# A change to a kernel

A Trainium2 kernel in raw Bass for eight cores. Each change is traced through the code before it is run; then its result is given, and at the end why.

## The inputs

The reference program's inputs, by name, type and shape, before any split over the cores:

~~~text
dense_ctx: float32 [512, 16]
ids: int32 [512, 39]
tbl_0: float32 [125000, 16]
tbl_1: float32 [1000, 16]
tbl_2: float32 [125000, 16]
tbl_3: float32 [125000, 16]
tbl_4: float32 [125000, 16]
tbl_5: float32 [125000, 16]
tbl_6: float32 [1250, 16]
tbl_7: float32 [1250, 16]
tbl_8: float32 [12500, 16]
tbl_9: float32 [1250, 16]
tbl_10: float32 [1000, 16]
tbl_11: float32 [12500, 16]
tbl_12: float32 [125000, 16]
tbl_13: float32 [125000, 16]
tbl_14: float32 [1000, 16]
tbl_15: float32 [1250, 16]
tbl_16: float32 [12500, 16]
tbl_17: float32 [1000, 16]
tbl_18: float32 [125000, 16]
tbl_19: float32 [12500, 16]
tbl_20: float32 [125000, 16]
tbl_21: float32 [125000, 16]
tbl_22: float32 [125000, 16]
tbl_23: float32 [125000, 16]
tbl_24: float32 [1000, 16]
tbl_25: float32 [125000, 16]
tbl_26: float32 [1000, 16]
tbl_27: float32 [12500, 16]
tbl_28: float32 [125000, 16]
tbl_29: float32 [12500, 16]
tbl_30: float32 [1250, 16]
tbl_31: float32 [1250, 16]
tbl_32: float32 [1000, 16]
tbl_33: float32 [1250, 16]
tbl_34: float32 [1250, 16]
tbl_35: float32 [12500, 16]
tbl_36: float32 [1250, 16]
tbl_37: float32 [12500, 16]
tbl_38: float32 [1250, 16]
W_top1: float32 [400, 512]
b_top1: float32 [512]
W_top2: float32 [512, 256]
b_top2: float32 [256]
W_top3: float32 [256, 1]
L0_rec_W0: float32 [128, 1521]
L0_rec_b0: float32 [128]
L0_rec_W1: float32 [128, 4992]
L0_rec_b1: float32 [128]
L0_rec_W2: float32 [128, 4992]
L0_rec_b2: float32 [128]
~~~

## The kernel

This version passes the check below.

~~~python
from contextlib import ExitStack
import numpy as np
import concourse.bass as bass
from concourse import mybir
ALU = mybir.AluOpType
ACT = mybir.ActivationFunctionType
AX_X = mybir.AxisListType.X
F32 = mybir.dt.float32
F32R = mybir.dt.float32r
I32 = mybir.dt.int32
CORES = 8
P = 128
BANK = 512
BATCH, F, D = 512, 39, 16
H = 128
B = BATCH // CORES
TILE_B = P // D
TILES = B // TILE_B
SINGLES = 2
GATHERS = 3
GATHER_F = F // GATHERS
ROWS = TILE_B * GATHER_F
NGATHER = TILES * GATHERS
SPREAD_GROUPS = [(2, 5), (5, TILES)]
def spread_group_of(t):
    return [a <= t < b for a, b in SPREAD_GROUPS].index(True)
NDELTA = (F + 1) // 2
PAIRS = NDELTA * F
CHUNK_DELTAS = P // F
PAIR_ROWS = CHUNK_DELTAS * F
PAIR_CHUNKS = -(-NDELTA // CHUNK_DELTAS)
PAD_PAIRS = PAIR_CHUNKS * PAIR_ROWS
QUAD_PARTS = [[(0, 2), (2, 4), (4, PAIR_CHUNKS)], [(0, 4), (4, PAIR_CHUNKS)]]
WRAPPED = F + NDELTA - 1
WRAPPED_ROWS = F + PAIR_CHUNKS * CHUNK_DELTAS - 1
WRAPPED_F = WRAPPED_ROWS - F - GATHER_F
JC = BANK // H
CHUNKS = -(-F // JC)
FIELDS = [list(range(c * JC, min(F, c * JC + JC))) for c in range(CHUNKS)]
VBANKS = 5
V_AT, SIDE_AT, QUAD_AT = [2, 3, 0, 1, 6], 4, [7, 5]
LAST_G2_AT, STRIPS = 2, 4
STRIP_B = TILE_B // STRIPS
STRIP = P // STRIPS
ACT_CHUNKS = [[1, 3, 5, 7, 9]] + [[2, 5, 8]] * 2 + [[1, 4, 6, 8]] * 4 + [[0, 2, 4]]
DVE_CHUNKS = [[c for c in range(CHUNKS) if c not in a] for a in ACT_CHUNKS]
NPROD = max(len(a) for a in ACT_CHUNKS)
G2_FIRST = 12
G2_FIELDS = [(0, G2_FIRST), (G2_FIRST, F + 1)]
FE = F + 1
K_TOP = 3
N1, N2 = 512, 256
M1, M2 = N1 // P, N2 // P
WIDE = 96
QUARTER = 32
QUARTERS = P // QUARTER
HALF_B = QUARTER
HALF_T = HALF_B // TILE_B
COL_B0, COL_B2, COL_BT1 = 0, 1, 2
COL_BT2 = COL_BT1 + M1
COL_WT3 = COL_BT2 + M2
NCOLS = COL_WT3 + M2
CONST_IDENT, CONST_TILE = 0, P
CONST_BSEL = CONST_TILE + TILE_B
CONST_JSEL = CONST_BSEL + TILE_B
CONST_FOLD = CONST_JSEL + GATHER_F
NCONST = CONST_FOLD + HALF_B
X0_AT = (PAIR_CHUNKS - QUAD_PARTS[1][0][1]) * P
SIDE_X1, SIDE_G2 = 0, P
SPREAD_EMB_AT = 0
PAIR_PRODUCTS_AT = 3
TURN_AT = 4
TURN_OUT_AT = 5
FORM_AT = {(0, 1): 1, (1, 0): 2, (2, 0): 3, (2, 7): 4, (3, 5): 5, (4, 3): 6, (5, 3): 7}
FIRST_AT = {(1, 1): 2, (2, 1): 3, (2, 8): 4, (3, 6): 5, (4, 4): 6, (5, 4): 7}
PRODUCTS_AT = {(1, 2): 2, (2, 2): 3, (2, 9): 4, (3, 8): 5, (4, 6): 6, (5, 6): 7}
G2_AT = {(2, 1): 0, (3, 1): 1, (4, 1): 2, (4, 9): 3, (5, 9): 4, (6, 9): 5, (7, 7): 6}
Z1_AT = 5
W2_AT = {6: (0, 2), 7: (4, 6, 8)}
LAYER0_FROM = [6, 5, 5] + [2] * (TILES - 3)
LAYER0_PARTS = [range(0, 3), range(3, 5), range(5, 7)]
SPREAD_IN = {3: 0, 6: 1}
Z3_TILE, Z3_AT = 6, 4
W1_AHEAD = [2] * 4 + [4] * (CHUNKS - 4)
LO_FIRST = 4
B1_AT = 4
WARM = [16, 4, 1, 0]
GATHER_STEPS = [9, 13, 17, 21, NGATHER]
def parts_done(t, n):
    return sum(len(QUAD_PARTS[u]) for u in range(t)) + n
def x0_done(t):
    return 2 * min(t, SINGLES) + max(t - SINGLES, 0) + 1
def dve_chunk(t, c):
    return c in DVE_CHUNKS[t]
def sums_done(t, c):
    before = sum(len(FIELDS[x]) for u in range(t) for x in DVE_CHUNKS[u])
    return before + sum(len(FIELDS[x]) for x in DVE_CHUNKS[t] if x <= c)
def muls_done(t, k):
    before = sum(len(FIELDS[x]) for u in range(t) for x in ACT_CHUNKS[u])
    return before + sum(len(FIELDS[x]) for x in ACT_CHUNKS[t][:k + 1])
def partials_done(t, i):
    return sum(len(ACT_CHUNKS[u]) + 1 for u in range(t)) + i
def build_program():
    return bass.Bass("TRN2", target_bir_lowering=False)
def bass_dlrm(nc, table, index, consts, cols, w0, b1, w1, w2, dense, wt1_h, wt1_d, wt2_h, y):
    ctx = ExitStack()
    with ctx:
        def sb(name, shape, dt=F32):
            return ctx.enter_context(nc.sbuf_tensor(name, shape, dt))
        def sem(name):
            return ctx.enter_context(nc.semaphore(name))
        index_raw = sb("index_raw", [ROWS, 2, NGATHER], I32)
        row_of = sb("row_of", [ROWS, NGATHER], I32)
        const_sb = sb("const_sb", [P, NCONST])
        col_sb = sb("col_sb", [P, NCOLS])
        ident = const_sb[:, CONST_IDENT:CONST_IDENT + P]
        tile_mask = const_sb[:, CONST_TILE:CONST_TILE + TILE_B]
        sample_mask = const_sb[0:ROWS, CONST_BSEL:CONST_BSEL + TILE_B]
        parts_fold = const_sb[:, CONST_FOLD:CONST_FOLD + HALF_B]
        field_select = const_sb[0:ROWS, CONST_JSEL:CONST_JSEL + GATHER_F]
        b1_row = sb("b1_row", [P, H])
        emb = sb("emb", [ROWS, NGATHER, D])
        emb_spread = sb("emb_spread", [ROWS, SINGLES, GATHERS, TILE_B, D])
        x0 = sb("x0", [P, TILES, WRAPPED])
        spread = sb("spread", [P, TILES, TILE_B, FE])
        quad_t = sb("quad_t", [P, 2, PAD_PAIRS])
        quad = sb("quad", [PAIR_ROWS, 2, PAIR_CHUNKS * P])
        w0_raw = sb("w0_raw", [PAIR_ROWS, 2, PAIR_CHUNKS * H])
        x0_rows = nc.dram_tensor("x0_rows", (TILES - SINGLES, WRAPPED_ROWS, P), F32, kind="Internal").ap()
        pair_second = w0_raw
        choose = sb("choose", [F, CHUNK_DELTAS, F])
        w0_sum = sb("w0_sum", [PAIR_ROWS, PAIR_CHUNKS * H])
        w_raw = sb("w_raw", [P, F * H])
        w1_hi = sb("w1_hi", [P, F * H], F32R)
        w1_lo = sb("w1_lo", [P, F * H], F32R)
        w2_sb = sb("w2_sb", [P, F * H])
        x1_hi = sb("x1_hi", [P, TILES, P], F32R)
        x1_lo = sb("x1_lo", [P, TILES, P], F32R)
        acc = sb("acc", [P, 2, 2 * H])
        prod = sb("prod", [P, 2, NPROD, JC * H])
        partial = sb("partial", [P, 2, JC * H])
        x2 = sb("x2", [P, 2, H])
        g2_flat = sb("g2_flat", [P, F * B + WIDE])
        g2_sb = g2_flat[:, 0:FE * B].rearrange("p (j b) -> p j b", b=B)
        z2 = g2_flat[:, F * B:F * B + WIDE]
        b0_x16 = sb("b0_x16", [P, 1])
        b2_x16 = sb("b2_x16", [P, 1])
        z1_raw = sb("z1_raw", [P, B])
        z1 = sb("z1", [P, WIDE])
        z3_parts = sb("z3_parts", [P, 2, H])
        z3 = sb("z3", [P, WIDE])
        dense_sb = sb("dense_sb", [D, WIDE])
        wt1 = sb("wt1", [P, K_TOP, N1])
        wt1_dense = sb("wt1_dense", [D, N1])
        wt2 = sb("wt2", [P, M1, N2])
        h1 = sb("h1", [P, M1, WIDE])
        h2 = sb("h2", [P, M2, WIDE])
        y_row = sb("y_row", [1, B])
        ps = ctx.enter_context(nc.psum_tensor("ps", [P, 8, BANK], F32))
        side = ps[:, SIDE_AT, :]
        quad_ps = [ps[:, at, :] for at in QUAD_AT]
        def v(g):
            return ps[:, V_AT[g % VBANKS], :]
        x0_ps = quad_ps[1][:, X0_AT:X0_AT + F]
        def quad_part_ps(t, a, b):
            half = QUAD_PARTS[1][0][1]
            if t == 0 and a < QUAD_PARTS[0][0][1]:
                return v(1)[0:PAIR_ROWS, a * P:b * P]
            if a < half:
                return quad_ps[0][0:PAIR_ROWS, a * P:b * P]
            return quad_ps[1][0:PAIR_ROWS, (a - half) * P:(b - half) * P]
        idle_ps = v(0)[:, 0:P]
        pair_first = quad_ps[1][0:PAIR_ROWS, 0:P]
        x1_ps = [side[:, SIDE_X1:SIDE_X1 + P] if t < SINGLES else quad_ps[0][:, 0:P] for t in range(TILES)]
        g2_ps = side[:, SIDE_G2:SIDE_G2 + TILE_B * FE]
        g2_last_ps = ps[:, LAST_G2_AT:LAST_G2_AT + STRIPS, 0:STRIP_B * FE]
        h1_ps = [(quad_ps[0] if c < M1 // 2 else v(2))[:, (c % 2) * WIDE:(c % 2 + 1) * WIDE] for c in range(M1)]
        z3_parts_ps = [quad_ps[1][:, 0:H], v(3)[:, 0:H]]
        z3_ps = [quad_ps[1][:, H:H + HALF_B], v(3)[:, H:H + HALF_B]]
        h2_ps = [v(4)[:, 0:WIDE], side[:, 0:WIDE]]
        y_ps = quad_ps[1][0:1, 0:WIDE]
        s_index, s_const, s_cols, s_b1, s_w0 = (sem(n) for n in ("s_index", "s_const", "s_cols", "s_b1", "s_w0"))
        s_w1 = [sem(f"s_w1_{c}") for c in range(CHUNKS)]
        s_w2 = sem("s_w2")
        s_top, s_out = sem("s_top"), sem("s_out")
        s_field = [[sem(f"s_field{t}_{n}") for n in range(GATHERS)] for t in range(SINGLES)]
        s_gathered = [sem(f"s_gathered{t}") for t in range(SINGLES, TILES)]
        s_x0_rows = [sem(f"s_x0_rows{t}") for t in range(SINGLES, TILES)]
        s_pairs = [sem(f"s_pairs{t}") for t in range(SINGLES, TILES)]
        s_row_of = sem("s_row_of")
        s_ready = sem("s_ready")
        s_zeros = sem("s_zeros")
        s_w0_sum = sem("s_w0_sum")
        s_w1_hi, s_w1_lo = sem("s_w1_hi"), sem("s_w1_lo")
        s_scaled = sem("s_scaled")
        s_emb_spread = sem("s_emb_spread")
        s_x0_ps = sem("s_x0_ps")
        s_x0 = sem("s_x0")
        s_spread = sem("s_spread")
        s_spread_group = sem("s_spread_group")
        s_quad_t = sem("s_quad_t")
        s_quad_ps = sem("s_quad_ps")
        s_quad = sem("s_quad")
        s_quad_rows = sem("s_quad_rows")
        s_first = sem("s_first")
        s_choose = sem("s_choose")
        s_x1_ps = sem("s_x1_ps")
        s_x1_hi, s_x1_lo = sem("s_x1_hi"), sem("s_x1_lo")
        s_z1 = sem("s_z1")
        s_v = sem("s_v")
        s_sum = sem("s_sum")
        s_mul = sem("s_mul")
        s_partial = sem("s_partial")
        s_x2 = sem("s_x2")
        s_g2_ps = sem("s_g2_ps")
        s_g2 = sem("s_g2")
        s_g2_last = sem("s_g2_last")
        s_z1_full = sem("s_z1_full")
        s_z3_parts_ps, s_z3_parts = sem("s_z3_parts_ps"), sem("s_z3_parts")
        s_z3_ps, s_z3 = sem("s_z3_ps"), sem("s_z3")
        s_h1_ps, s_h2_ps, s_y_ps = sem("s_h1_ps"), sem("s_h2_ps"), sem("s_y_ps")
        s_h1_act, s_h1_dve, s_h2_act, s_h2_dve = (sem(n) for n in ("s_h1_act", "s_h1_dve", "s_h2_act", "s_h2_dve"))
        s_y = sem("s_y")
        def chunk_cols(c):
            return slice(FIELDS[c][0] * H, (FIELDS[c][-1] + 1) * H)
        block = ctx.enter_context(nc.Block())
        @block.sync
        def _(sp):
            sp.dma_start(index_raw[:, :, :], index).then_inc(s_index, 16)
            sp.dma_start(const_sb[:, :], consts).then_inc(s_const, 16)
            sp.dma_start(w0_raw[:, :, :], w0).then_inc(s_w0, 16)
            sp.dma_start(col_sb[:, :], cols).then_inc(s_cols, 16)
            for c in range(CHUNKS):
                if c >= W1_AHEAD[c]:
                    sp.wait_ge(s_w1[c - W1_AHEAD[c]], 16)
                if c == B1_AT:
                    sp.dma_start(b1_row[:, :], b1.broadcast_to([P, H])).then_inc(s_b1, 16)
                sp.dma_start(w_raw[:, chunk_cols(c)], w1[:, chunk_cols(c)]).then_inc(s_w1[c], 16)
            def lay_w2(c):
                a, b = FIELDS[c][0] * H, (FIELDS[c + 1][-1] + 1) * H
                sp.dma_start(w2_sb[:, a:b], w2[:, a:b]).then_inc(s_w2, 16)
            def lay_rows(t):
                g = t * GATHERS
                sp.wait_ge(s_gathered[t - SINGLES], 16 * GATHERS)
                sp.dma_start(x0_rows[t - SINGLES, 0:F, :].rearrange("(g f) (b d) -> (f b) g d", g=GATHERS, d=D),
                             emb[:, g:g + GATHERS, :]).then_inc(s_x0_rows[t - SINGLES], 16)
                for at, one, n in ((F, g, GATHER_F), (F + GATHER_F, g + 1, WRAPPED_F)):
                    sp.dma_start(x0_rows[t - SINGLES, at:at + n, :].rearrange("f (b d) -> (f b) d", d=D),
                                 emb[0:n * TILE_B, one, :]).then_inc(s_x0_rows[t - SINGLES], 16)
            def lay_pairs(t):
                rows = x0_rows[t - SINGLES, :, :]
                sp.wait_ge(s_x0_rows[t - SINGLES], 48)
                if t - 2 >= SINGLES:
                    sp.wait_ge(s_quad_rows, t - 1 - SINGLES)
                else:
                    sp.wait_ge(s_w0_sum, 1)
                for e in range(CHUNK_DELTAS):
                    second = bass.AP(tensor=rows.tensor, offset=rows.offset + e * P,
                                     ap=[[P, F], [CHUNK_DELTAS * P, PAIR_CHUNKS], [1, P]])
                    sp.dma_start(pair_second[e * F:(e + 1) * F, t % 2, :].rearrange("j (c p) -> j c p", p=P),
                                 second).then_inc(s_pairs[t - SINGLES], 16)
            for t in range(SINGLES, TILES):
                lay_rows(t)
                lay_pairs(t)
                for c in W2_AT.get(t, ()):
                    lay_w2(c)
            sp.wait_ge(s_zeros, 1)
            sp.dma_start(dense_sb[:, 0:B], dense).then_inc(s_top, 16)
            sp.dma_start(wt1_dense[:, :], wt1_d).then_inc(s_top, 16)
            sp.dma_start(wt1[:, :, :], wt1_h).then_inc(s_top, 16)
            sp.dma_start(wt2[:, :, :], wt2_h).then_inc(s_top, 16)
            sp.wait_ge(s_y, 1)
            sp.dma_start(y, y_row[:, :]).then_inc(s_out, 16)
            sp.wait_ge(s_out, 16)
        @block.gpsimd
        def _(pool):
            def gather(g):
                t, n = divmod(g, GATHERS)
                nc.gpsimd.indirect_dma_start(
                    emb[:, g, :], None, table, bass.IndirectOffsetOnAxis(row_of[:, g:g + 1], 0)).then_inc(
                        s_field[t][n] if t < SINGLES else s_gathered[t - SINGLES], 16)
            def spread_x0(t):
                pool.wait_ge(s_x0, x0_done(t))
                pool.wait_ge(s_ready, 1)
                nc.gpsimd.tensor_tensor(
                    spread[:, t, :, 0:F], tile_mask.unsqueeze(2).broadcast_to([P, TILE_B, F]),
                    x0[:, t, 0:F].unsqueeze(1).broadcast_to([P, TILE_B, F]), ALU.mult).then_inc(s_spread, 1)
            def sum_products(t, gathers):
                into, last = partial[:, t % 2, :], len(ACT_CHUNKS[t]) - 1
                gathers = list(gathers)
                for k in range(1, last + 1):
                    w = len(FIELDS[ACT_CHUNKS[t][k]]) * H
                    if k > 1:
                        pool.wait_ge(s_partial, partials_done(t, k - 1))
                    elif t >= 2:
                        pool.wait_ge(s_x2, t - 1)
                    pool.wait_ge(s_mul, muls_done(t, k))
                    nc.gpsimd.tensor_tensor(into[:, 0:w], prod[:, t % 2, 0, 0:w] if k == 1 else into[:, 0:w],
                                            prod[:, t % 2, k, 0:w], ALU.add).then_inc(s_partial, 1)
                    if gathers:
                        gather(gathers.pop(0))
                pool.wait_ge(s_partial, partials_done(t, last))
                nc.gpsimd.tensor_tensor(into[:, 0:2 * H], into[:, 0:2 * H], into[:, 2 * H:4 * H],
                                        ALU.add).then_inc(s_partial, 1)
                for g in gathers:
                    gather(g)
            def finish_x2(t):
                into = partial[:, t % 2, :]
                pool.wait_ge(s_partial, partials_done(t, len(ACT_CHUNKS[t])))
                if t < TILES - 1:
                    pool.wait_ge(s_sum, sums_done(t, CHUNKS))
                    nc.gpsimd.tensor_tensor(into[:, 0:2 * H], into[:, 0:2 * H], acc[:, t % 2, :],
                                            ALU.add).then_inc(s_partial, 1)
                    pool.wait_ge(s_partial, partials_done(t + 1, 0))
                if t >= 2:
                    pool.wait_ge(s_g2_ps, t - 1)
                nc.gpsimd.tensor_tensor(x2[:, t % 2, :], into[:, 0:H], into[:, H:2 * H], ALU.add).then_inc(s_x2, 1)
            for one in (z1, z2, z3, dense_sb):
                nc.gpsimd.memset(one[:, B:WIDE], 0.0)
            for several in (h1, h2):
                ins = nc.gpsimd.memset(several[:, :, B:WIDE], 0.0)
            ins.then_inc(s_zeros, 1)
            pool.wait_ge(s_index, 16)
            nc.gpsimd.tensor_tensor(row_of[:, :], index_raw[:, 0, :], index_raw[:, 1, :], ALU.add).then_inc(s_row_of, 1)
            pool.wait_ge(s_row_of, 1)
            for g in range(GATHER_STEPS[0]):
                if g == SINGLES * GATHERS:
                    pool.wait_ge(s_x1_ps, 1)
                gather(g)
            pool.wait_ge(s_const, 16)
            for t in range(TILES):
                if t < SINGLES:
                    spread_x0(t)
                sum_products(t, range(GATHER_STEPS[t], GATHER_STEPS[t + 1]) if t < len(GATHER_STEPS) - 1 else ())
                finish_x2(t)
        @block.scalar
        def _(act):
            def w1_high(c):
                act.wait_ge(s_w1[c], 16)
                nc.scalar.activation(w1_hi[:, chunk_cols(c)], w_raw[:, chunk_cols(c)], ACT.Copy).then_inc(s_w1_hi, 1)
            def copy_x0(t):
                act.wait_ge(s_x0_ps, t + 1)
                nc.scalar.activation(x0[:, t, 0:F], x0_ps, ACT.Copy).then_inc(s_x0, 1)
                if t < SINGLES:
                    nc.scalar.activation(x0[:, t, F:WRAPPED], x0_ps[:, 0:WRAPPED - F], ACT.Copy).then_inc(s_x0, 1)
            def spread_part(group, n):
                a, b = SPREAD_GROUPS[group]
                if n == 0:
                    act.wait_ge(s_ready, 1)
                    act.wait_ge(s_x0, x0_done(b - 1))
                nc.scalar.activation(spread[:, a:b, n, 0:F], x0[:, a:b, 0:F], ACT.Copy,
                                     scale=tile_mask[:, n:n + 1]).then_inc(s_spread_group, 1)
            def copy_quad(t):
                for part, (a, b) in enumerate(QUAD_PARTS[t]):
                    act.wait_ge(s_quad_ps, parts_done(t, part + 1))
                    nc.scalar.activation(quad[:, t % 2, a * P:b * P], quad_part_ps(t, a, b), ACT.Copy).then_inc(s_quad, 1)
            def x1_high(t):
                if t == 0:
                    act.wait_ge(s_cols, 16)
                act.wait_ge(s_x1_ps, t + 1)
                nc.scalar.activation(x1_hi[:, t, :], x1_ps[t], ACT.Identity,
                                     bias=col_sb[:, COL_B0:COL_B0 + 1]).then_inc(s_x1_hi, 1)
            def products(t, c):
                k = ACT_CHUNKS[t].index(c)
                act.wait_ge(s_v, t * CHUNKS + c + 1)
                if t >= 2 and k == 0:
                    act.wait_ge(s_x2, t - 1)
                for x, j in enumerate(FIELDS[c]):
                    nc.scalar.activation(prod[:, t % 2, k, x * H:(x + 1) * H],
                                         v(t * CHUNKS + c)[:, x * H:(x + 1) * H],
                                         ACT.Copy, scale=x0[:, t, j:j + 1]).then_inc(s_mul, 1)
            def g2_out(t):
                act.wait_ge(s_g2_ps, t + 1)
                nc.scalar.activation(g2_sb[:, :, t * TILE_B:(t + 1) * TILE_B],
                                     g2_ps.rearrange("p (b j) -> p j b", b=TILE_B), ACT.Copy).then_inc(s_g2, 1)
            def z3_out(half):
                act.wait_ge(s_z3_parts_ps, half + 1)
                nc.scalar.activation(z3_parts[:, half, :], z3_parts_ps[half], ACT.Copy).then_inc(s_z3_parts, 1)
            def z3_full(half):
                act.wait_ge(s_z3_ps, half + 1)
                nc.scalar.activation(z3[:, half * HALF_B:(half + 1) * HALF_B], z3_ps[half], ACT.Identity,
                                     bias=b2_x16[:, 0:1]).then_inc(s_z3, 1)
            act.wait_ge(s_const, 16)
            nc.scalar.activation(choose[:, :, :], ident[0:F, 0:F].unsqueeze(1).broadcast_to([F, CHUNK_DELTAS, F]),
                                 ACT.Copy).then_inc(s_choose, 1)
            for c in range(2):
                w1_high(c)
            copy_x0(0)
            w1_high(2)
            copy_quad(0)
            w1_high(3)
            x1_high(0)
            nc.scalar.mul(b0_x16[:, :], col_sb[:, COL_B0:COL_B0 + 1], float(D)).then_inc(s_scaled, 1)
            nc.scalar.mul(b2_x16[:, :], col_sb[:, COL_B2:COL_B2 + 1], float(D)).then_inc(s_scaled, 1)
            for t in range(TILES):
                for c in range(CHUNKS):
                    if t == 0 and c + LO_FIRST < CHUNKS:
                        w1_high(c + LO_FIRST)
                    if c == TURN_OUT_AT and t + 1 < SINGLES:
                        copy_quad(t + 1)
                    if t in SPREAD_IN and c < TILE_B:
                        spread_part(SPREAD_IN[t], c)
                    if (t, c - 1) in FORM_AT:
                        copy_x0(FORM_AT[t, c - 1])
                    if c == LAYER0_FROM[t] + len(LAYER0_PARTS) and t + 1 < TILES:
                        x1_high(t + 1)
                    if not dve_chunk(t, c):
                        products(t, c)
                    if (t, c) in G2_AT:
                        g2_out(G2_AT[t, c])
                    if (t, c) == (Z3_TILE, 7):
                        z3_out(0)
                    if (t, c) == (Z3_TILE, 9):
                        z3_full(0)
                    if (t, c) == (TILES - 1, Z1_AT):
                        act.wait_ge(s_z1, TILES)
                        act.wait_ge(s_scaled, 2)
                        nc.scalar.activation(z1[:, 0:B], z1_raw[:, :], ACT.Identity,
                                             bias=b0_x16[:, 0:1]).then_inc(s_z1_full, 1)
            z3_out(1)
            z3_full(1)
            act.wait_ge(s_h1_ps, 1)
            for c in range(M1 // 2):
                nc.scalar.activation(h1[:, c, 0:B], h1_ps[c][:, 0:B], ACT.Relu,
                                     bias=col_sb[:, COL_BT1 + c:COL_BT1 + c + 1]).then_inc(s_h1_act, 1)
            act.wait_ge(s_h2_ps, 1)
            nc.scalar.activation(h2[:, 0, 0:B], h2_ps[0][:, 0:B], ACT.Relu, bias=col_sb[:, COL_BT2:COL_BT2 + 1]).then_inc(s_h2_act, 1)
            act.wait_ge(s_y_ps, 1)
            nc.scalar.activation(y_row[:, :], y_ps[:, 0:B], ACT.Copy).then_inc(s_y, 1)
        @block.vector
        def _(dve):
            def w1_low(c):
                dve.wait_ge(s_w1_hi, c + 1)
                nc.vector.tensor_tensor(w1_lo[:, chunk_cols(c)], w_raw[:, chunk_cols(c)], w1_hi[:, chunk_cols(c)].bitcast(F32),
                                        ALU.subtract).then_inc(s_w1_lo, 1)
            def spread_emb(t):
                if t == 0:
                    dve.wait_ge(s_const, 16)
                for n in range(GATHERS):
                    dve.wait_ge(s_field[t][n], 16)
                    nc.vector.tensor_tensor(
                        emb_spread[:, t, n, :, :],
                        emb[0:ROWS, t * GATHERS + n, :].unsqueeze(1).broadcast_to([ROWS, TILE_B, D]),
                        sample_mask.unsqueeze(2).broadcast_to([ROWS, TILE_B, D]), ALU.mult).then_inc(s_emb_spread, 1)
            def pair_products(t):
                dve.wait_ge(s_x0, x0_done(t) + 1)
                one = x0[:, t, 0:F]
                for part in QUAD_PARTS[t]:
                    a, b = part[0] * CHUNK_DELTAS, min(part[1] * CHUNK_DELTAS, NDELTA)
                    shifted = bass.AP(tensor=one.tensor, offset=one.offset + a, ap=[one.ap[0], [1, b - a], [1, F]])
                    nc.vector.tensor_tensor(
                        quad_t[:, t % 2, a * F:b * F].rearrange("p (e j) -> p e j", j=F),
                        one.unsqueeze(1).broadcast_to([P, b - a, F]), shifted, ALU.mult).then_inc(s_quad_t, 1)
            def row_products(t):
                dve.wait_ge(s_pairs[t - SINGLES], 16 * CHUNK_DELTAS)
                dve.wait_ge(s_first, t - SINGLES + 1)
                dve.wait_ge(s_x1_ps, t - 1)
                nc.vector.tensor_tensor(
                    quad[:, t % 2, :].rearrange("q (c p) -> q c p", p=P),
                    pair_second[:, t % 2, :].rearrange("q (c p) -> q c p", p=P),
                    pair_first.unsqueeze(1).broadcast_to([PAIR_ROWS, PAIR_CHUNKS, P]),
                    ALU.mult).then_inc(s_quad_rows, 1)
            def x1_low(t):
                dve.wait_ge(s_x1_hi, t + 1)
                nc.vector.scalar_tensor_tensor(out=x1_lo[:, t, :], in0=x1_ps[t], scalar=col_sb[:, COL_B0:COL_B0 + 1],
                                               in1=x1_hi[:, t, :].bitcast(F32), op0=ALU.add,
                                               op1=ALU.subtract).then_inc(s_x1_lo, 1)
                nc.vector.tensor_reduce(z1_raw[:, t * TILE_B:(t + 1) * TILE_B],
                                        x1_ps[t].rearrange("p (b d) -> p b d", d=D), AX_X, ALU.add).then_inc(s_z1, 1)
            def sums(t, c):
                done = sums_done(t, c) - len(FIELDS[c])
                k = done - sums_done(t, -1)
                dve.wait_ge(s_v, t * CHUNKS + c + 1)
                if t == 0 and k == 0:
                    dve.wait_ge(s_b1, 16)
                if k == 0 and t >= 2:
                    dve.wait_ge(s_x2, t - 1)
                for x, j in enumerate(FIELDS[c]):
                    into = acc[:, t % 2, (k % 2) * H:(k % 2) * H + H]
                    term = v(t * CHUNKS + c)[:, x * H:(x + 1) * H]
                    weight = x0[:, t, j:j + 1]
                    if k >= 2:
                        dve.wait_ge(s_sum, done - 1)
                    if k == 1:
                        nc.vector.tensor_scalar(into, term, weight, None, ALU.mult).then_inc(s_sum, 1)
                    else:
                        nc.vector.scalar_tensor_tensor(out=into, in0=term, scalar=weight,
                                                       in1=b1_row[:, :] if k == 0 else into,
                                                       op0=ALU.mult, op1=ALU.add).then_inc(s_sum, 1)
                    k += 1
                    done += 1
            for slot in range(2):
                nc.vector.memset(quad_t[:, slot, PAIRS:PAD_PAIRS], 0.0)
            dve.wait_ge(s_const, 16)
            nc.vector.tensor_copy(spread[:, :, :, F], tile_mask.unsqueeze(1).broadcast_to([P, TILES, TILE_B])).then_inc(s_ready, 1)
            dve.wait_ge(s_w0, 16)
            nc.vector.tensor_tensor(w0_sum[:, :], w0_raw[:, 0, :], w0_raw[:, 1, :], ALU.add).then_inc(s_w0_sum, 1)
            w1_low(0)
            spread_emb(0)
            w1_low(1)
            pair_products(0)
            w1_low(2)
            w1_low(3)
            x1_low(0)
            for t in range(TILES):
                for c in range(CHUNKS):
                    if t == 0 and c + LO_FIRST < CHUNKS:
                        w1_low(c + LO_FIRST)
                    if c == SPREAD_EMB_AT and t + 1 < SINGLES:
                        spread_emb(t + 1)
                    if c == PAIR_PRODUCTS_AT and t + 1 < SINGLES:
                        pair_products(t + 1)
                    if dve_chunk(t, c):
                        sums(t, c)
                    if c == LAYER0_FROM[t] + len(LAYER0_PARTS) and t + 1 < TILES:
                        x1_low(t + 1)
                    if (t, c) in PRODUCTS_AT:
                        row_products(PRODUCTS_AT[t, c])
            t = TILES - 1
            dve.wait_ge(s_g2_ps, TILES)
            for n, (a, b) in enumerate(G2_FIELDS):
                nc.vector.tensor_copy(
                    g2_sb[:, a:b, t * TILE_B:(t + 1) * TILE_B].rearrange("p j (s b) -> p s j b", b=STRIP_B),
                    g2_last_ps.rearrange("p s (b j) -> p s j b", b=STRIP_B)[:, :, a:b, :]).then_inc(s_g2_last, 1)
            dve.wait_ge(s_h1_ps, 2)
            for c in range(M1 // 2, M1):
                nc.vector.tensor_scalar(h1[:, c, 0:B], h1_ps[c][:, 0:B], col_sb[:, COL_BT1 + c:COL_BT1 + c + 1], 0.0,
                                        ALU.add, ALU.max).then_inc(s_h1_dve, 1)
            dve.wait_ge(s_h2_ps, 2)
            nc.vector.tensor_scalar(h2[:, 1, 0:B], h2_ps[1][:, 0:B], col_sb[:, COL_BT2 + 1:COL_BT2 + 2], 0.0,
                                    ALU.add, ALU.max).then_inc(s_h2_dve, 1)
        @block.tensor
        def _(pe):
            def form_x0(t):
                if t >= SINGLES:
                    pe.wait_ge(s_quad, parts_done(SINGLES, 0))
                    pe.wait_ge(s_x0, x0_done(t) - 1)
                    if t > SINGLES:
                        pe.wait_ge(s_quad_rows, t - SINGLES)
                elif t > 0:
                    pe.wait_ge(s_quad, parts_done(t, 0))
                if t < SINGLES:
                    for n in range(GATHERS):
                        pe.wait_ge(s_emb_spread, t * GATHERS + n + 1)
                        ins = nc.tensor.matmul(x0_ps[:, n * GATHER_F:(n + 1) * GATHER_F],
                                               emb_spread[:, t, n, :, :].rearrange("r b d -> r (b d)"), field_select,
                                               start=True, stop=True)
                else:
                    pe.wait_ge(s_pairs[t - SINGLES], 16 * CHUNK_DELTAS)
                    ins = nc.tensor.transpose(x0_ps, pair_second[0:F, t % 2, 0:P], ident[0:F, 0:F])
                ins.then_inc(s_x0_ps, 1)
            def form_first(t):
                pe.wait_ge(s_choose, 1)
                pe.wait_ge(s_x0, x0_done(t))
                if t > SINGLES:
                    pe.wait_ge(s_quad_rows, t - SINGLES)
                nc.tensor.matmul(pair_first, choose[:, :, :].rearrange("r e j -> r (e j)"),
                                 pair_second[0:F, t % 2, 0:P], start=True, stop=True).then_inc(s_first, 1)
            def turn_pairs(t):
                if t > 0:
                    pe.wait_ge(s_quad, parts_done(t, 0))
                    pe.wait_ge(s_x0, x0_done(t) + 1)
                for part, (a, b) in enumerate(QUAD_PARTS[t]):
                    pe.wait_ge(s_quad_t, parts_done(t, part + 1))
                    for c in range(a, b):
                        ins = nc.tensor.transpose(quad_part_ps(t, c, c + 1),
                                                  quad_t[:, t % 2, c * PAIR_ROWS:(c + 1) * PAIR_ROWS], ident)
                    ins.then_inc(s_quad_ps, 1)
            def layer0(t, chunks):
                if t == 0:
                    pe.wait_ge(s_w0_sum, 1)
                elif chunks[0] == 0:
                    if t == SINGLES:
                        pe.wait_ge(s_quad, parts_done(SINGLES, 0))
                    else:
                        pe.wait_ge(s_z1, t)
                for c in chunks:
                    if t < SINGLES:
                        pe.wait_ge(s_quad, parts_done(t, [c < b for a, b in QUAD_PARTS[t]].index(True) + 1))
                    else:
                        pe.wait_ge(s_quad_rows, t - SINGLES + 1)
                    ins = nc.tensor.matmul(x1_ps[t], w0_sum[:, c * H:(c + 1) * H], quad[:, t % 2, c * P:(c + 1) * P],
                                           start=(c == 0), stop=(c == PAIR_CHUNKS - 1))
                if chunks[-1] == PAIR_CHUNKS - 1:
                    ins.then_inc(s_x1_ps, 1)
            def layer1(t, c):
                g = t * CHUNKS + c
                if c == 0:
                    pe.wait_ge(s_x1_hi, t + 1)
                if t == 0:
                    pe.wait_ge(s_w1_lo, c + 1)
                if g >= VBANKS:
                    u, e = divmod(g - VBANKS, CHUNKS)
                    if dve_chunk(u, e):
                        pe.wait_ge(s_sum, sums_done(u, e))
                    else:
                        pe.wait_ge(s_mul, muls_done(u, ACT_CHUNKS[u].index(e)))
                out = v(g)[:, 0:len(FIELDS[c]) * H]
                nc.tensor.matmul(out, x1_hi[:, t, :], w1_hi[:, chunk_cols(c)], start=True, stop=False)
                nc.tensor.matmul(out, x1_hi[:, t, :], w1_lo[:, chunk_cols(c)], start=False, stop=False)
                if c == 0:
                    pe.wait_ge(s_x1_lo, t + 1)
                nc.tensor.matmul(out, x1_lo[:, t, :], w1_hi[:, chunk_cols(c)], start=False, stop=True).then_inc(s_v, 1)
            def form_g2(t):
                if t < SINGLES:
                    pe.wait_ge(s_spread, t + 1)
                else:
                    pe.wait_ge(s_spread_group, TILE_B * (spread_group_of(t) + 1))
                if t == 0:
                    pe.wait_ge(s_z1, SINGLES)
                else:
                    pe.wait_ge(s_g2, t)
                pe.wait_ge(s_x2, t + 1)
                nc.tensor.matmul(g2_ps, x2[:, t % 2, :], spread[:, t, :, :].rearrange("p b j -> p (b j)"),
                                 start=True, stop=True).then_inc(s_g2_ps, 1)
            def last_g2(term, first=False, last=False):
                t = TILES - 1
                for n in range(STRIPS):
                    rows = slice(n * STRIP, (n + 1) * STRIP)
                    ins = nc.tensor.matmul(
                        g2_last_ps[:, n, :], term[rows, :],
                        spread[rows, t, n * STRIP_B:(n + 1) * STRIP_B, :].rearrange("p b j -> p (b j)"),
                        start=first, stop=last)
                return ins
            def z3_terms(half, fields):
                for j in fields:
                    q = j % QUARTERS
                    ins = nc.tensor.matmul(z3_parts_ps[half][q * QUARTER:(q + 1) * QUARTER, :],
                                           g2_sb[:, j, half * HALF_B:(half + 1) * HALF_B], w2_sb[:, j * H:(j + 1) * H],
                                           start=(j < QUARTERS), stop=(j >= F - QUARTERS))
                if fields[-1] == F - 1:
                    ins.then_inc(s_z3_parts_ps, 1)
            def fold_z3(half):
                pe.wait_ge(s_z3_parts, half + 1)
                nc.tensor.matmul(z3_ps[half], z3_parts[:, half, :], parts_fold, start=True, stop=True).then_inc(s_z3_ps, 1)
            def keep_warm(n):
                for _ in range(n):
                    nc.tensor.matmul(idle_ps, ident, ident, start=True, stop=True)
            pe.wait_ge(s_const, 16)
            keep_warm(WARM[0])
            form_x0(0)
            keep_warm(WARM[1])
            turn_pairs(0)
            keep_warm(WARM[2])
            layer0(0, range(PAIR_CHUNKS))
            keep_warm(WARM[3])
            for t in range(TILES):
                for c in range(CHUNKS):
                    layer1(t, c)
                    if c == TURN_AT and t + 1 < SINGLES:
                        turn_pairs(t + 1)
                    if 0 <= c - LAYER0_FROM[t] < len(LAYER0_PARTS) and t + 1 < TILES:
                        layer0(t + 1, LAYER0_PARTS[c - LAYER0_FROM[t]])
                    if (t, c) in FORM_AT:
                        form_x0(FORM_AT[t, c])
                    if (t, c) in FIRST_AT:
                        form_first(FIRST_AT[t, c])
                    if (t, c) == (Z3_TILE, Z3_AT):
                        pe.wait_ge(s_w2, 16 * (CHUNKS // 2))
                        pe.wait_ge(s_g2, HALF_T)
                        pe.wait_ge(s_quad_rows, TILES - SINGLES)
                        z3_terms(0, range(F))
                    if (t, c) == (Z3_TILE, 8):
                        fold_z3(0)
                    if (t, c) in G2_AT:
                        form_g2(G2_AT[t, c])
            def add_z2(chunks):
                for c in chunks:
                    nc.tensor.matmul(h1_ps[c], wt1[:, 1, c * P:(c + 1) * P], z2[:, :], start=False, stop=False,
                                     skip_group_check=True)
            pe.wait_ge(s_zeros, 1)
            pe.wait_ge(s_z1_full, 1)
            pe.wait_ge(s_top, 64)
            pe.wait_ge(s_z3, 1)
            def add_dense(chunks):
                for c in chunks:
                    nc.tensor.matmul(h1_ps[c], wt1_dense[:, c * P:(c + 1) * P], dense_sb[:, :], start=False, stop=False,
                                     skip_group_check=True)
            def add_z1(chunks):
                for c in chunks:
                    nc.tensor.matmul(h1_ps[c], wt1[:, 0, c * P:(c + 1) * P], z1[:, :], start=(c % 2 == 0), stop=False,
                                     skip_group_check=True)
            add_z1(range(M1 // 2))
            add_dense(range(M1 // 2))
            pe.wait_ge(s_sum, sums_done(TILES - 1, 7))
            add_z1(range(M1 // 2, M1))
            t, added = TILES - 1, sums_done(TILES - 1, CHUNKS)
            last_half = (added - sums_done(t, -1) - 1) % 2
            pe.wait_ge(s_spread_group, TILE_B * len(SPREAD_GROUPS))
            pe.wait_ge(s_g2, TILES - 1)
            pe.wait_ge(s_mul, muls_done(t, len(ACT_CHUNKS[t]) - 1))
            pe.wait_ge(s_sum, added - 1)
            last_g2(acc[:, t % 2, (1 - last_half) * H:(2 - last_half) * H], first=True)
            pe.wait_ge(s_x2, TILES)
            last_g2(x2[:, t % 2, :])
            pe.wait_ge(s_sum, added)
            last_g2(acc[:, t % 2, last_half * H:(last_half + 1) * H], last=True).then_inc(s_g2_ps, 1)
            add_dense(range(M1 // 2, M1))
            pe.wait_ge(s_g2, TILES - 1)
            for n, (a, b) in enumerate(G2_FIELDS):
                pe.wait_ge(s_g2_last, n + 1)
                z3_terms(1, range(a, min(b, F)))
            add_z2(range(M1 // 2))
            fold_z3(1)
            add_z2(range(M1 // 2, M1))
            pe.wait_ge(s_z3, 2)
            for c in range(M1):
                ins = nc.tensor.matmul(h1_ps[c], wt1[:, 2, c * P:(c + 1) * P], z3[:, :], start=False, stop=True,
                                       skip_group_check=True)
                if c % 2 == 1:
                    ins.then_inc(s_h1_ps, 1)
            for c in range(M2):
                for k in range(M1):
                    if c == 0 and k < M1 // 2:
                        pe.wait_ge(s_h1_act, k + 1)
                    elif c == 0:
                        pe.wait_ge(s_h1_dve, k - M1 // 2 + 1)
                    ins = nc.tensor.matmul(h2_ps[c], wt2[:, k, c * P:(c + 1) * P], h1[:, k, :], start=(k == 0),
                                           stop=(k == M1 - 1))
                ins.then_inc(s_h2_ps, 1)
            for k in range(M2):
                pe.wait_ge(s_h2_dve if k else s_h2_act, 1)
                ins = nc.tensor.matmul(y_ps, col_sb[:, COL_WT3 + k:COL_WT3 + k + 1], h2[:, k, :], start=(k == 0),
                                       stop=(k == M2 - 1))
            ins.then_inc(s_y_ps, 1)
def constants():
    out = np.zeros((P, NCONST), np.float32)
    out[:, CONST_IDENT:CONST_IDENT + P] = np.eye(P, dtype=np.float32)
    for p in range(P):
        out[p, CONST_TILE + p // D] = 1.0
        out[p, CONST_FOLD + p % HALF_B] = 1.0
    for r in range(ROWS):
        out[r, CONST_BSEL + r % TILE_B] = 1.0
        out[r, CONST_JSEL + r // TILE_B] = 1.0
    return out
def gather_layout(fields):
    parts = fields.reshape(TILES, TILE_B, GATHERS, GATHER_F)
    return np.ascontiguousarray(parts.transpose(3, 1, 0, 2).reshape(ROWS, NGATHER))
def pair_layout(w):
    rows = np.zeros((PAD_PAIRS, H), np.float32)
    for q in range(PAIRS):
        delta, j = divmod(q, F)
        rows[q] = w[:, j, (j + delta) % F]
    return rows.reshape(PAIR_CHUNKS, PAIR_ROWS, H).transpose(1, 0, 2).reshape(PAIR_ROWS, PAIR_CHUNKS * H)
def columns(a):
    return np.asarray(a).reshape(-1, P).T
def kernel(**inputs):
    from concourse.bass_utils import run_bass_kernel_spmd as run
    nc = build_program()
    maps = [{} for _ in range(CORES)]
    def given(name, each):
        each = [np.ascontiguousarray(a) for a in each]
        for c in range(CORES):
            maps[c][f"in_{name}_dram"] = each[c % len(each)]
        return nc.dram_tensor(f"in_{name}_dram", each[0].shape, mybir.dt.from_np(each[0].dtype), kind="ExternalInput").ap()
    tables = [np.asarray(inputs[f"tbl_{j}"]) for j in range(F)]
    starts = np.cumsum([0] + [len(a) for a in tables[:-1]]).astype(np.int32)
    ids = np.asarray(inputs["ids"]).reshape(CORES, B, F)
    first_rows = gather_layout(np.broadcast_to(starts, (B, F)))
    index = [np.stack([gather_layout(ids[c]), first_rows], axis=1) for c in range(CORES)]
    w0 = np.asarray(inputs["L0_rec_W0"]).reshape(H, F, F)
    w0_turned = pair_layout(w0.transpose(0, 2, 1))
    w0_turned = w0_turned.copy()
    for q in range(F):
        w0_turned[q % PAIR_ROWS, (q // PAIR_ROWS) * H:(q // PAIR_ROWS + 1) * H] = 0.0
    w0_both = np.stack([pair_layout(w0), w0_turned], axis=1)
    w1 = np.asarray(inputs["L0_rec_W1"]).reshape(H, F, H).transpose(2, 1, 0).reshape(H, F * H)
    w2 = np.asarray(inputs["L0_rec_W2"]).reshape(H, F, H).transpose(2, 1, 0).reshape(H, F * H)
    cols = np.concatenate([columns(inputs[k]) for k in ("L0_rec_b0", "L0_rec_b2", "b_top1", "b_top2", "W_top3")], axis=1)
    dense = np.asarray(inputs["dense_ctx"]).reshape(CORES, B, D).transpose(0, 2, 1)
    wt1 = np.asarray(inputs["W_top1"])
    wt2 = np.asarray(inputs["W_top2"])
    y = nc.dram_tensor("out_y_dram", (1, B), F32, kind="ExternalOutput").ap()
    bass_dlrm(
        nc, given("table", [np.concatenate(tables, axis=0)]), given("index", index), given("consts", [constants()]),
        given("cols", [cols]), given("w0", [w0_both]), given("b1", [np.asarray(inputs["L0_rec_b1"]).reshape(1, H)]),
        given("w1", [w1]), given("w2", [w2]), given("dense", list(dense)),
        given("wt1", [wt1[:K_TOP * P].reshape(K_TOP, P, N1).transpose(1, 0, 2)]), given("wt1_dense", [wt1[K_TOP * P:]]),
        given("wt2", [wt2.reshape(M1, P, N2).transpose(1, 0, 2)]), y)
    r = run(nc, maps, core_ids=list(range(CORES)))
    return np.concatenate([r.results[c]["out_y_dram"] for c in range(CORES)], axis=0).reshape(BATCH, 1)
~~~

## The check

Each version is built for the chip and then run in the instruction-level simulator with its race detector on. The run must end, and the outputs must be finite and agree with the reference within bounds. A version can fail by a data race, a semaphore race, a deadlock, NaN or inf, wrong values, a read of memory that it has not written, or a refusal by the build. The simulator fills memory that was never written with NaN and refuses most reads of bytes that still belong to an earlier tile.

## Change 1, to the kernel above

~~~diff
--- before.py
+++ after.py
@@ -85,6 +85,7 @@
 LO_FIRST = 4
 B1_AT = 4
 WARM = [16, 4, 1, 0]
+IN_FLIGHT = 2
 GATHER_STEPS = [9, 13, 17, 21, NGATHER]
 def parts_done(t, n):
     return sum(len(QUAD_PARTS[u]) for u in range(t)) + n
@@ -276,6 +277,12 @@
         def _(pool):
             def gather(g):
                 t, n = divmod(g, GATHERS)
+                if g >= IN_FLIGHT:
+                    u, m = divmod(g - IN_FLIGHT, GATHERS)
+                    if u < SINGLES:
+                        pool.wait_ge(s_field[u][m], 16)
+                    else:
+                        pool.wait_ge(s_gathered[u - SINGLES], 16 * (m + 1))
                 nc.gpsimd.indirect_dma_start(
                     emb[:, g, :], None, table, bass.IndirectOffsetOnAxis(row_of[:, g:g + 1], 0)).then_inc(
                         s_field[t][n] if t < SINGLES else s_gathered[t - SINGLES], 16)
~~~

### Trace

1. Hunks.
 - Hunk 1 adds the constant `IN_FLIGHT = 2`; no buffer is touched.
 - Hunk 2 adds a wait on the Pool queue inside `gather(g)`, before `indirect_dma_start`, for `g >= 2`. It reads `s_field[u][m]` (SINGLES tiles) or `s_gathered[u - SINGLES]`. No increment, tile, PSUM bank, shape or address changes.

2. Sizes. TILE_B = 128/16 = 8, B = 64, TILES = 8, GATHERS = 3, NGATHER = 24, SINGLES = 2. Gathers 0..5 belong to tiles 0 and 1, each with its own semaphore. Gathers 6..23 belong to tiles 2..7, and three gathers share one `s_gathered[t - SINGLES]`, each adding 16.

3. First trips, by hand.
 - g=0 and g=1: no wait.
 - g=2: divmod(0,3) = (0,0), wait `s_field[0][0]` >= 16.
 - g=3 waits `s_field[0][1]`, g=4 `s_field[0][2]`, g=5 `s_field[1][0]`.
 - g=6: after `pool.wait_ge(s_x1_ps, 1)`, divmod(4,3) = (1,1), wait `s_field[1][1]`. g=7 waits `s_field[1][2]`.

 Each of these semaphores receives exactly one DMA's 16, so each wait has one possible source.

4. Can a wait name a gather not yet issued? The target is always g-2. Pool issues gathers in ascending order: `range(GATHER_STEPS[0])` gives 0..8, then 9..12, 13..16, 17..20, 21..23 in tiles 0..3. So g-2 is always issued earlier on the same queue. Its completion needs only `row_of`, the table and the `emb` slot, and no later Pool instruction. No cycle arises; the new waits only delay the Pool sums. The `s_x1_ps` wait before gather 6 depends on gathers 0..2 of tile 0 and on other engines' work, all of which precede it. Deadlock is ruled out here.

5. Middle trip, g=8. divmod(6,3) = (2,0), so the line is `pool.wait_ge(s_gathered[0], 16 * (0 + 1))`. What has been issued on `s_gathered[0]` at that point? Gather 6 (tile 2, n=0) and gather 7 (tile 2, n=1), each with `then_inc(..., 16)`. Is 7 ordered after 6 finishes? The wait in front of gather 7 was on gather 5, so 6 and 7 are both in flight.

6. Can gather 7's increments meet the wait meant for gather 6? The Trainium skill's DMA page says a DMA's 16 comes as separate +1 writes from engines that finish independently. It gives exactly this case: with two DMAs in flight on one semaphore, a wait for 16·(k+1) can pass before DMA k has landed, because DMA k+1's early completions fill the count. It also states that DMAs on the same queue are not ordered by issue. So >= 16 can be met by gather 6, by gather 7, or by a mixture. Nothing in the printed lines orders the two increments.

7. Next trips.
 - g=9: (2,1), wait >= 32 with gathers 6, 7 and 8 issued on that semaphore; any two of them may supply it, although gather 6 is not certain to have finished. The same fault again.
 - g=10: (2,2), wait >= 48, the whole total, so it is unambiguous. Outstanding then: gather 9 on `s_gathered[1]`, a different semaphore.
 - g=11: (3,0), wait `s_gathered[1]` >= 16 with 9 and 10 issued: ambiguous.

 The pattern repeats for every later tile. On the last trip g=23, (7,0) waits `s_gathered[5]` >= 16 with 21 and 22 both issued and unordered.

8. Does the early pass corrupt data? Each gather writes its own `emb[:, g, :]`, and `lay_rows` still waits `16 * GATHERS` = 48, the full total. Tile 0 and 1 readers use `s_field`. So values stay right and no memory access becomes unordered; the throttle is merely unreliable. The fault is in the semaphore itself, not in the bytes.

9. How did the earlier code use this semaphore? Its only wait was 48, when all three increments must be in, so their order did not matter. The partial thresholds 16 and 32 are new, and they are what exposes the unordered increments.

10. Weighing. Operands are legal, no space is added, and no cycle or data hazard turns up. The unordered pair is structural and present from g=8 on every schedule: a wait for 16 that either of two DMAs can meet. The race detector is expected to report it there, before any output forms. The remaining doubt is whether the detector takes one Pool queue's gathers as ordered. The forecast is a semaphore race.

Verdict before the run: it fails with a semaphore race (chance of passing: 8 in 100).

### Result

The version failed with a semaphore race.

~~~text
SemaphoreRace: Pool (I-170) waits for semaphore $124 s_gathered2 >= 16, which can be met by Pool (I-166) (incremented it to 16) and also by Pool (I-169) (incremented it to 32): on hardware the wait may pass after either.
~~~

## Trying a fix

Steps 5 and 6 found it: I-170 is the wait for 16 before gather 8, I-166 and I-169 are gathers 6 and 7, bringing `s_gathered2` to 16 and 32. Each gather needs its own semaphore, which also mends every later partial wait; `lay_rows` then waits on all three.

~~~diff
--- before.py
+++ after.py
@@ -186,5 +186,5 @@
         s_top, s_out = sem("s_top"), sem("s_out")
         s_field = [[sem(f"s_field{t}_{n}") for n in range(GATHERS)] for t in range(SINGLES)]
-        s_gathered = [sem(f"s_gathered{t}") for t in range(SINGLES, TILES)]
+        s_gathered = [[sem(f"s_gathered{t}_{n}") for n in range(GATHERS)] for t in range(SINGLES, TILES)]
         s_x0_rows = [sem(f"s_x0_rows{t}") for t in range(SINGLES, TILES)]
         s_pairs = [sem(f"s_pairs{t}") for t in range(SINGLES, TILES)]
@@ -243,5 +243,6 @@
             def lay_rows(t):
                 g = t * GATHERS
-                sp.wait_ge(s_gathered[t - SINGLES], 16 * GATHERS)
+                for n in range(GATHERS):
+                    sp.wait_ge(s_gathered[t - SINGLES][n], 16)
                 sp.dma_start(x0_rows[t - SINGLES, 0:F, :].rearrange("(g f) (b d) -> (f b) g d", g=GATHERS, d=D),
                              emb[:, g:g + GATHERS, :]).then_inc(s_x0_rows[t - SINGLES], 16)
@@ -283,8 +284,8 @@
                         pool.wait_ge(s_field[u][m], 16)
                     else:
-                        pool.wait_ge(s_gathered[u - SINGLES], 16 * (m + 1))
+                        pool.wait_ge(s_gathered[u - SINGLES][m], 16)
                 nc.gpsimd.indirect_dma_start(
                     emb[:, g, :], None, table, bass.IndirectOffsetOnAxis(row_of[:, g:g + 1], 0)).then_inc(
-                        s_field[t][n] if t < SINGLES else s_gathered[t - SINGLES], 16)
+                        s_field[t][n] if t < SINGLES else s_gathered[t - SINGLES][n], 16)
             def spread_x0(t):
                 pool.wait_ge(s_x0, x0_done(t))
~~~

Each of the 18 gathers of tiles 2 to 7 now raises its own semaphore once, so every wait for 16 has one source. `lay_rows` still waits for all three gathers of its tile before reading `emb`. The cost is twelve more semaphores, on a list of fewer than a hundred. Pool waits only on earlier gathers, so no cycle appears. The small remaining risk is a reserved semaphore range or a second fault hidden behind the first. Chance of passing: 94 in 100.

The patched version passed the check.

The pass confirms that separate semaphores end the report; it was not run on a chip. The patch cures the fault and keeps the limit of two gathers in flight, at the price of twelve semaphores. "Each gather needs its own semaphore" is too strong: two used in turn would also leave one gather in flight on each. "Pool waits only on earlier gathers" holds for the added waits; Pool also waits on `s_x1_ps`, for example.

## Why change 1 failed

The Trainium skill's DMA page gives the rule: with two DMAs in flight on one semaphore, the later one's completions can fill the count meant for the earlier. Before the change the one wait was for `16 * GATHERS`, which needs all three.

On a chip (not run) the wait could pass early, with more than two gathers in flight. The data stayed safe: each gather has its own `emb[:, g, :]`, and `lay_rows` waited for 48.

The trace in hindsight. The forecast was right. Steps 5 and 6 decided it, and step 8 correctly kept the data safe behind the wait for 48.

Two statements overreach. Step 4 says "the new waits only delay the Pool sums", but each wait stands in front of `indirect_dma_start`, so it also delays the gathers, and the waits in front of gathers 2 to 8 run before any `sum_products`; its finding of no cycle stands, and the patched version, which has as many throttle waits on the same gathers, ran to its end. Step 7 says "The pattern repeats for every later tile", but tile 7 has only the wait for 16, at g=23; its waits for 32 and 48 would need gathers 24 and 25, and NGATHER is 24. The ambiguous waits are two for each of tiles 2 to 6 and one for tile 7, 11 in all.

Step 10's doubt is settled for these waits: the detector does not take the increments that two gathers in flight on one Pool queue make to one semaphore as ordered.

To carry over. When a change adds a wait for part of the total on a semaphore that several DMAs in flight increment, check which of them can supply that count; a wait for the full total does not justify a wait for 16 or 32.
